# Edge-list loading and padding, the placement of the record writes, and the batch size of the edge scatter

A Trainium2 kernel in raw Bass, reviewed for correctness before it was run.

## The reference

~~~python
import numpy as np
import jax
import jax.numpy as jnp
def _softmax(x, axis=-1):
    return jax.nn.softmax(x, axis=axis)
def _gelu(x):
    return jax.nn.gelu(x, approximate=True)
def _silu(x):
    return jax.nn.silu(x)
def _sigmoid(x):
    return jax.nn.sigmoid(x)
def _layernorm(x, axis=-1, eps=1e-05):
    m = jnp.mean(x, axis=axis, keepdims=True)
    v = jnp.var(x, axis=axis, keepdims=True)
    return (x - m) / jnp.sqrt(v + eps)
def _scatter_add(tgt, idx, src, axis=0):
    return tgt.at[idx].add(src)
def _segment_sum(src, seg, n):
    return jax.ops.segment_sum(src, seg, n)
kernel_name = 'mk_gps_d1_gnn_r8_d37a01'
def setup_inputs(seed: int=0):
    np.random.seed(seed)
    _w = jnp.asarray
    def _rec_inputs():
        import jax
        import jax.numpy as jnp
        _gk = jax.random.key(seed)
        x = -0.0003713 + 1 * jax.random.normal(jax.random.fold_in(_gk, 1), (6250, 256), jnp.float32)
        src = jax.random.randint(jax.random.fold_in(_gk, 2), (100000,), 0, 6250, jnp.int32)
        dst = jnp.minimum((6250 * jax.random.uniform(jax.random.fold_in(_gk, 3), (100000,)) ** 2.0).astype(jnp.int32), 49999)
        _o = jnp.argsort(dst, stable=True)
        src = src[_o]
        dst = dst[_o]
        return (x, src, dst)
    x, src, dst = _rec_inputs()
    def _L0_gnn_setup():
        import jax, jax.numpy as jnp
        import numpy as np
        N = 6250
        E = 200000
        F_IN = 256
        F_OUT = 256
        ALPHA = 0.2
        key = jax.random.key(seed)
        ks = jax.random.split(key, 7)
        x = jax.random.normal(ks[0], (N, F_IN), dtype=jnp.float32)
        row = jax.random.randint(ks[1], (E,), 0, N, dtype=jnp.int32)
        col = jax.random.randint(ks[2], (E,), 0, N, dtype=jnp.int32)
        W_w = jax.random.normal(ks[3], (F_IN, F_OUT), dtype=jnp.float32) / np.sqrt(F_IN).astype(np.float32)
        W_b = jax.random.normal(ks[4], (F_OUT,), dtype=jnp.float32) * 0.01
        a_w = jax.random.normal(ks[5], (2 * F_OUT,), dtype=jnp.float32) / np.sqrt(2 * F_OUT).astype(np.float32)
        a_b = jax.random.normal(ks[6], (1,), dtype=jnp.float32) * 0.01
        return {'x': x, 'W_w': W_w, 'W_b': W_b, 'a_w': a_w, 'a_b': a_b, 'row': row, 'col': col}
    _L0_gnn_all = _L0_gnn_setup()
    _L0_gnn_in = {k: v for k, v in _L0_gnn_all.items() if k in ('W_w', 'W_b', 'a_w', 'a_b')}
    del _L0_gnn_all
    def _L0_mix_setup():
        import jax, jax.numpy as jnp
        import numpy as np
        NUM_HEADS = 8
        key = jax.random.key(seed)
        ks = jax.random.split(key, 5)
        B, N, C = (8, 2048, 256)
        x = jax.random.normal(ks[0], (B, N, C), dtype=jnp.float32)
        Wq = jax.random.normal(ks[1], (C, C), dtype=jnp.float32) * 0.02
        Wkv = jax.random.normal(ks[2], (2 * C, C), dtype=jnp.float32) * 0.02
        Wproj = jax.random.normal(ks[3], (C, C), dtype=jnp.float32) * 0.02
        bproj = jnp.zeros((C,), dtype=jnp.float32)
        return {'x': x, 'Wq': Wq, 'Wkv': Wkv, 'Wproj': Wproj, 'bproj': bproj}
    _L0_mix_all = _L0_mix_setup()
    _L0_mix_in = {k: v for k, v in _L0_mix_all.items() if k in ('Wq', 'Wkv', 'Wproj', 'bproj')}
    del _L0_mix_all
    def _L0_ffn_setup():
        import jax, jax.numpy as jnp
        import numpy as np
        NUM_EXPERTS = 8
        TOP_K = 2
        B, S, D = (8, 1024, 256)
        def _moe(tokens, router_w, w1, b1, w2, b2):
            N = tokens.shape[0]
            E = router_w.shape[0]
            logits = tokens.astype(jnp.float32) @ router_w.astype(jnp.float32).T
            probs = jax.nn.softmax(logits, axis=-1)
            rw, re = jax.lax.top_k(probs, TOP_K)
            if TOP_K > 1:
                rw = rw / jnp.maximum(rw.sum(-1, keepdims=True), 1e-12)
            rw = rw.astype(tokens.dtype)
            combine = jnp.zeros((N, E), tokens.dtype).at[jnp.arange(N)[:, None], re].set(rw)
            out = tokens
            for e in range(E):
                h = jax.nn.gelu(tokens @ w1[e] + b1[e], approximate=False)
                y = h @ w2[e] + b2[e]
                out = out + combine[:, e:e + 1] * y
            return out
        key = jax.random.key(seed)
        ks = jax.random.split(key, 4)
        scale = 1.0 / np.sqrt(D).astype(np.float32)
        return {'input_embeddings': jax.random.normal(ks[0], (B, S, D), jnp.float32), 'router_w': jax.random.normal(ks[1], (NUM_EXPERTS, D), jnp.float32) * scale, 'w1': jax.random.normal(ks[2], (NUM_EXPERTS, D, D), jnp.float32) * scale, 'b1': jnp.zeros((NUM_EXPERTS, D), jnp.float32), 'w2': jax.random.normal(ks[3], (NUM_EXPERTS, D, D), jnp.float32) * scale, 'b2': jnp.zeros((NUM_EXPERTS, D), jnp.float32)}
    _L0_ffn_all = _L0_ffn_setup()
    _L0_ffn_in = {k: v for k, v in _L0_ffn_all.items() if k in ('router_w', 'w1', 'b1', 'w2', 'b2')}
    del _L0_ffn_all
    return {'x': x, 'src': src, 'dst': dst, 'L0_gnn_W_w': _L0_gnn_in['W_w'], 'L0_gnn_W_b': _L0_gnn_in['W_b'], 'L0_gnn_a_w': _L0_gnn_in['a_w'], 'L0_gnn_a_b': _L0_gnn_in['a_b'], 'L0_mix_Wq': _L0_mix_in['Wq'], 'L0_mix_Wkv': _L0_mix_in['Wkv'], 'L0_mix_Wproj': _L0_mix_in['Wproj'], 'L0_mix_bproj': _L0_mix_in['bproj'], 'L0_ffn_router_w': _L0_ffn_in['router_w'], 'L0_ffn_w1': _L0_ffn_in['w1'], 'L0_ffn_b1': _L0_ffn_in['b1'], 'L0_ffn_w2': _L0_ffn_in['w2'], 'L0_ffn_b2': _L0_ffn_in['b2']}
def reference(x, src, dst, L0_gnn_W_w, L0_gnn_W_b, L0_gnn_a_w, L0_gnn_a_b, L0_mix_Wq, L0_mix_Wkv, L0_mix_Wproj, L0_mix_bproj, L0_ffn_router_w, L0_ffn_w1, L0_ffn_b1, L0_ffn_w2, L0_ffn_b2):
    import jax
    import jax.numpy as jnp
    def _L0_gnn_ref(x, W_w, W_b, a_w, a_b, row, col):
        import jax, jax.numpy as jnp
        import numpy as np
        N = 6250
        E = 200000
        F_IN = 256
        F_OUT = 256
        ALPHA = 0.2
        Wh = x @ W_w + W_b
        f_dst_part = Wh @ a_w[:F_OUT]
        f_row_part = Wh @ a_w[F_OUT:]
        e = f_dst_part[col] + f_row_part[row] + a_b[0]
        e = jnp.where(e > 0, e, ALPHA * e)
        m = jax.ops.segment_max(e, row, num_segments=N)
        ex = jnp.exp(e - m[row])
        denom = jax.ops.segment_sum(ex, row, num_segments=N)
        att = ex / denom[row]
        h_prime = jax.ops.segment_sum(att[:, None] * Wh[col], row, num_segments=N)
        return jax.nn.relu(h_prime)
    def _L0_mix_ref(x, Wq, Wkv, Wproj, bproj):
        import jax, jax.numpy as jnp
        import numpy as np
        NUM_HEADS = 8
        B, N, C = x.shape
        h = NUM_HEADS
        d = C // h
        q = jnp.einsum('bnc,oc->bno', x, Wq).reshape(B, N, h, d).transpose(0, 2, 1, 3)
        kv = jnp.einsum('bnc,oc->bno', x, Wkv).reshape(B, N, 2, h, d)
        k = kv[:, :, 0].transpose(0, 2, 1, 3)
        v = kv[:, :, 1].transpose(0, 2, 1, 3)
        q = jax.nn.elu(q) + 1.0
        k = jax.nn.elu(k) + 1.0
        k_sum = k.sum(axis=2)
        D_inv = 1.0 / jnp.maximum(jnp.einsum('bhnd,bhd->bhn', q, k_sum), 1e-06)
        context = jnp.einsum('bhnd,bhne->bhde', k, v)
        attn = jnp.einsum('bhnd,bhde->bhne', q, context) * D_inv[..., None]
        out = attn.transpose(0, 2, 1, 3).reshape(B, N, C)
        out = jnp.einsum('bnc,oc->bno', out, Wproj) + bproj
        return out
    def _L0_ffn_ref(input_embeddings, router_w, w1, b1, w2, b2):
        import jax, jax.numpy as jnp
        import numpy as np
        NUM_EXPERTS = 8
        TOP_K = 2
        B, S, D = (8, 1024, 256)
        def _moe(tokens, router_w, w1, b1, w2, b2):
            N = tokens.shape[0]
            E = router_w.shape[0]
            logits = tokens.astype(jnp.float32) @ router_w.astype(jnp.float32).T
            probs = jax.nn.softmax(logits, axis=-1)
            rw, re = jax.lax.top_k(probs, TOP_K)
            if TOP_K > 1:
                rw = rw / jnp.maximum(rw.sum(-1, keepdims=True), 1e-12)
            rw = rw.astype(tokens.dtype)
            combine = jnp.zeros((N, E), tokens.dtype).at[jnp.arange(N)[:, None], re].set(rw)
            out = tokens
            for e in range(E):
                h = jax.nn.gelu(tokens @ w1[e] + b1[e], approximate=False)
                y = h @ w2[e] + b2[e]
                out = out + combine[:, e:e + 1] * y
            return out
        b, s, d = input_embeddings.shape
        tokens = input_embeddings.reshape(b * s, d)
        return _moe(tokens, router_w, w1, b1, w2, b2).reshape(b, s, d)
    xn = _layernorm(x, axis=-1)
    x = x + _L0_gnn_ref(xn, L0_gnn_W_w, L0_gnn_W_b, L0_gnn_a_w, L0_gnn_a_b, src, dst) + _L0_mix_ref(xn[None], L0_mix_Wq, L0_mix_Wkv, L0_mix_Wproj, L0_mix_bproj)[0]
    x = x + _L0_ffn_ref(_layernorm(x, axis=-1)[None], L0_ffn_router_w, L0_ffn_w1, L0_ffn_b1, L0_ffn_w2, L0_ffn_b2)[0]
    return x
_drawn_inputs = setup_inputs
def setup_inputs(seed=0):
    import zlib
    import numpy as np
    out = dict(_drawn_inputs(seed))
    spreads = {'L0_mix_bproj': (0.0, 0.1), 'L0_ffn_b1': (0.0, 0.327), 'L0_ffn_b2': (0.0, 0.1)}
    factors = {'L0_gnn_W_b': 3.9, 'L0_mix_Wq': 8.0, 'L0_mix_Wkv': 8.0, 'L0_mix_Wproj': 8.0}
    for name, (base, spread) in spreads.items():
        noise = np.random.default_rng([zlib.crc32(name.encode()), seed]).standard_normal(out[name].shape)
        drawn = base * np.exp(spread * noise) if base else spread * noise
        out[name] = jnp.asarray(drawn.astype(out[name].dtype))
    for name, factor in factors.items():
        out[name] = (out[name] * factor).astype(out[name].dtype)
    return out
~~~

## The kernel before

This version passed the check below.

Parts that the change does not touch are left out, as marked.

~~~python
from contextlib import ExitStack
import concourse.bass as bass
from concourse import mybir
F32 = mybir.dt.float32
I32 = mybir.dt.int32
U16 = mybir.dt.uint16
BF16 = mybir.dt.bfloat16
F16 = mybir.dt.float16
ALU = mybir.AluOpType
ACT = mybir.ActivationFunctionType
AX = mybir.AxisListType
P = 128
ds = bass.ds
def graph_layer(nc, x, src, dst, W_w, W_b, a_w, a_b, Wq, Wkv, Wproj, bproj, router_w, w1, b1, w2, b2, out):
    N, D = x.shape
    E = src.shape[0]
    X = router_w.shape[0]
    H = 8
    DH = D // H
    ALPHA = 0.2
    W = -(-N // P)
    LAST = N - (W - 1) * P
    EC = -(-E // P)
    EFULL = E // EC
    EREST = E - EFULL * EC
    GT = 4
    GE = GT * P
    GR = 6
    NG = (E + (GE - 1) * W + W - 1) // GE
    NGL = (NG - GR) // GR
    T = NG * GT
    TP = T + -(-EC // P)
    SC = 16
    SH = SC // 2
    FIRST = 8 * SC
    U7 = max(u for u in range(1, 8) if W % u == 0)
    TW = D + 2
    MG = NG
    NB = 4
    FULL = (W - 1) // NB
    REST = W - FULL * NB
    NB = 4
    FULL = (W - 1) // NB
    REST = W - FULL * NB
    SV = 2
    table = nc.dram_tensor("table", [W * P, TW], F32).ap()
    binned = nc.dram_tensor("binned", [P * TP, 2], I32).ap()
    with ExitStack() as ctx:
        def sb(name, shape, dt=F32):
            return ctx.enter_context(nc.sbuf_tensor(name, shape, dt))
        def sem(name):
            return ctx.enter_context(nc.semaphore(name))
        xs = sb("xs", [P, W, D])
        work = sb("work", [P, W * TW])
        tab = work[:, :].rearrange("p (w c) -> p w c", w=W)
        tabh = work[:, :].bitcast(F16).rearrange("p (w c) -> p w c", w=W)
        place = [0]
        def part(*shape):
            n = 1
            for k in shape:
                n *= k
            a, place[0] = place[0], place[0] + n
            assert place[0] <= W * TW
            names = [f"d{k}" for k in range(len(shape))]
            v = work[:, a:a + n]
# ... lines 66 to 70 left out
        WE = X * 2 * D
# ... lines 72 to 85 left out
        onesh = big[0:33, free + X * D // 2:free + X * D // 2 + P // 2].bitcast(F16)
        assert free + X * D // 2 + P // 2 <= 2 * W * P
        wraw = big[:, 0:8 * D].rearrange("p (n c) -> p n c", n=8)
        b1r = big[0:X, 8 * D:9 * D]
# ... lines 90 to 107 left out
        epsc = sb("epsc", [P, 1])
        srci = part(EC).bitcast(I32)
        dsti = part(EC).bitcast(I32)
        rank = part(2, EC)
        posf = part(EC)
        winb = part(EC // 2).bitcast(BF16)
        maskb = part(2, EC // 2).bitcast(BF16)
        onebf = part(EC // 2).bitcast(BF16)
        slot = sb("slot", [P, EC], I32)
        lst = sb("lst", [P, TP, 2], I32)
        rec = lst[:, 0:EC, :]
        lst_f = lst[:, :, :].rearrange("p t c -> p (t c)").bitcast(F32)
        cnt = sb("cnt", [P, W])
# ... lines 121 to 163 left out
        G = part(GR, GT, TW)
        Gh = work[:, 0:GR * GT * TW].bitcast(F16).rearrange("p (r j c) -> p r j c", r=GR, j=GT)
        hot = part(GR, GT, P // 2).bitcast(F16)
        V = part(2, GT, P)
        OT = part(2, GT, P)
# ... lines 169 to 173 left out
        U = part(D + 1)
# ... lines 175 to 177 left out
        fdp = sb("fdp", [P, GR, GT])
        mloc = sb("mloc", [P, GR])
        mx = sb("mx", [P, GR])
        cc = sb("cc", [P, GR])
        pr = m4[:, :, GT + 2:GT + 4]
        gc = sb("gc", [P, GR])
        gg = sb("gg", [P, GR])
        s1 = sb("s1", [P, GR, GT])
        s2 = sb("s2", [P, GR, GT])
        s3 = sb("s3", [P, GR, GT])
        s4 = sb("s4", [P, GR, GT])
        w4 = sb("w4", [P, GR, GT])
        w4h = sb("w4h", [P, GR, GT], F16)
        w4l = sb("w4l", [P, GR, GT])
        dn = sb("dn", [P, 1])
        rd = sb("rd", [P, 1])
        x2 = (xn[:, :], wh[:, :])
        x2T = (xnT[:, :, :], prod[:, 0, :].rearrange("p (h c) -> p h c", h=2))
        norms = (0, 2, 3)
        lg, ex, sc, one1, one2 = (lst_f[:, n * W * X:(n + 1) * W * X].rearrange("p (w e) -> p w e", e=X)
                                  for n in range(5))
        comb = slot[:, 0:W * X].bitcast(F32).rearrange("p (w e) -> p w e", e=X)
        from_end = sb("from_end", [P, X])
        started = sb("started", [P, 6])
        none = sb("none", [P, 5])
        top, key, tot, rt = cnt, ntf, tend, base
        bank = [ctx.enter_context(nc.psum_tensor(f"bank{n}", [P, 512], F32)) for n in range(8)]
        loaded = {n: sem("loaded_" + n) for n in ("edges", "x", "raw", "weights", "experts", "list")}
        filled = sem("filled")
        consts = sem("consts")
        masks = sem("masks")
        blank = sem("blank")
        dv = sem("dv")
        counted, r_mask, r_scan, r_set = sem("counted"), sem("r_mask"), sem("r_scan"), sem("r_set")
        prefix, ntc_done, slot_done = sem("prefix"), sem("ntc_done"), sem("slot_done")
        staged = [sem(f"staged{i}") for i in range(2)]
        scattered = [sem(f"scattered{i}") for i in range(2)]
        wt_ps, wt_sb = sem("wt_ps"), sem("wt_sb")
        stat1, stat2, stat3, std_done, rstd_done = sem("stat1"), sem("stat2"), sem("stat3"), sem("std_done"), sem("rstd_done")
        n_xn, n_xt, n_xnT, n_wh, n_kv, n_q, n_tab, n_tab2, n_fd, n_hi, n_lo, n_kraw, n_kk, n_qraw, n_qT, n_ctx = (
            sem("n_" + k) for k in ("xn", "xt", "xnT", "wh", "kv", "q", "tab", "tab2", "fd", "hi", "lo", "kraw", "kk", "qraw", "qT",
                                    "ctx"))
        ctx_zero = sem("ctx_zero")
        table_out = sem("table_out")
        c_in, c_ps = sem("c_in"), sem("c_ps")
        tiles_in, meta_ps, meta_sb = sem("tiles_in"), sem("meta_ps"), sem("meta_sb")
        bd_done = sem("bd_done")
        a_qs, a_num, a_dm, a_di, a_att, a_at, a_attT, a_pj, a_mix, a_x = (
            sem("a_" + k) for k in ("qs", "num", "dm", "di", "att", "at", "attT", "pj", "mix", "x"))
        listed, carried = sem("listed"), sem("carried")
        rows_in = [sem(f"rows_in{i}") for i in range(GR)]
        (e_m4, e_fdp, e_hot, e_V, e_VT, e_ml, e_mx, e_cc, e_R, e_gc, e_gg, e_OT, e_EX, e_s1, e_s2,
         e_s3, e_s4, e_w4, e_w4l, e_Sl, e_S, e_A, e_U) = (sem("e_" + k) for k in (
             "m4", "fdp", "hot", "V", "VT", "ml", "mx", "cc", "R", "gc", "gg", "OT", "EX", "s1", "s2",
             "s3", "s4", "w4", "w4l", "Sl", "S", "A", "U"))
        f_dn, f_rd, f_hh, f_x = (sem("f_" + k) for k in ("dn", "rd", "hh", "x"))
        w_hi, w_lo, b_parts = sem("w_hi"), sem("w_lo"), sem("b_parts")
        m_st, m_ag0, m_ag, m_sd, m_rs, m_x2, m_x1, m_xt, m_xhi, m_xlo, m_lg, m_diff, m_ex, m_comb = (
            sem("m_" + k) for k in ("st", "ag0", "ag", "sd", "rs", "x2", "x1", "xt", "xhi", "xlo", "lg", "diff", "ex",
                                    "comb"))
        m_up, m_gelu, m_hi, m_lo, m_y, m_acc, m_out = (
            sem("m_" + k) for k in ("up", "gelu", "hi", "lo", "y", "acc", "out"))
        binned_p = binned.rearrange("(p t) c -> p t c", t=TP)
        assert MG <= 512
        turned, spreads, sums = (0, 6), (1, 7), (2, 3)
        def row(a, n):
            return a.rearrange("(a n) -> a n", a=1).to_broadcast([n, a.shape[0]])
        block = ctx.enter_context(nc.Block())
        @block.sync
        def _(sp):
            sp.wait_ge(filled, 2)
            a = EFULL // 16 * 16
            for arr, buf in ((src, srci), (dst, dsti)):
                sp.dma_start(buf[0:a, :], arr[0:a * EC].rearrange("(p c) -> p c", c=EC)).then_inc(loaded["edges"], 16)
                sp.dma_start(buf[a:EFULL, :], arr[a * EC:EFULL * EC].rearrange("(p c) -> p c", c=EC)
                             ).then_inc(loaded["edges"], 16)
                sp.dma_start(buf[EFULL:EFULL + 1, 0:EREST], arr[EFULL * EC:E].rearrange("(p c) -> p c", p=1)
                             ).then_inc(loaded["edges"], 16)
            sp.wait_ge(filled, 3)
            sp.dma_start(xs[:, 0:W - 1, :], x[0:(W - 1) * P, :].rearrange("(w p) c -> p w c", p=P)
                         ).then_inc(loaded["x"], 16)
            sp.dma_start(xs[0:LAST, W - 1, :], x[(W - 1) * P:N, :]).then_inc(loaded["x"], 16)
            sp.wait_ge(filled, 5)
            sp.dma_start(binned_p, lst[:, :, :]).then_inc(blank, 16)
            sp.dma_start(wraw[:, 0:2, :], Wq.rearrange("(h p) c -> p h c", p=P)).then_inc(loaded["raw"], 16)
            sp.dma_start(wraw[:, 2:6, :], Wkv.rearrange("(h p) c -> p h c", p=P)).then_inc(loaded["raw"], 16)
            sp.dma_start(wraw[:, 6:8, :], Wproj.rearrange("(h p) c -> p h c", p=P)).then_inc(loaded["raw"], 16)
            sp.dma_start(rws, router_w).then_inc(loaded["raw"], 16)
            sp.dma_start(b1r, b1).then_inc(loaded["raw"], 16)
            sp.dma_start(wws[:, :, :], W_w.rearrange("(h p) c -> p h c", p=P)).then_inc(loaded["weights"], 16)
            sp.dma_start(wbb[:, :], row(W_b, P)).then_inc(loaded["weights"], 16)
            sp.dma_start(adst[:, :], row(a_w[0:D], P)).then_inc(loaded["weights"], 16)
            sp.dma_start(asrc[:, :], row(a_w[D:2 * D], P)).then_inc(loaded["weights"], 16)
            sp.dma_start(abb[:, :], row(a_b, P)).then_inc(loaded["weights"], 16)
            sp.dma_start(bpb[:, :], row(bproj, P)).then_inc(loaded["weights"], 16)
            sp.wait_ge(n_fd, 2 * W)
            sp.wait_ge(n_hi, W)
            sp.wait_ge(n_lo, W)
            sp.dma_start(table.rearrange("(w p) c -> p w c", p=P), tab[:, :, :]).then_inc(table_out, 16)
            sp.wait_ge(a_qs, W)
            sp.dma_start(stagew_e, w1.rearrange("e (h p) f -> p e h f", p=P)).then_inc(loaded["experts"], 16)
            sp.wait_ge(w_hi, 1)
            sp.wait_ge(w_lo, 1)
            sp.dma_start(stagew_e, w2.rearrange("e (h p) f -> p e h f", p=P)).then_inc(loaded["experts"], 16)
            sp.wait_ge(w_hi, 2)
            sp.wait_ge(w_lo, 2)
            for n in (0, 32):
                sp.dma_start(stageb[n:n + 1, :], b2.rearrange("(a e) d -> a (e d)", a=1)
                             ).then_inc(loaded["experts"], 16)
            sp.wait_ge(scattered[0], 16 * (SH * (EC // SC) + min(SH, EC % SC)))
            sp.wait_ge(scattered[1], 16 * (SH * (EC // SC) + max(0, EC % SC - SH)))
            sp.dma_start(lst[:, :, :], binned_p).then_inc(loaded["list"], 16)
            def result(i, n):
                rows = ds(i * (NB * P), n * P)
                sp.dma_start(out[rows, :].rearrange("(w p) c -> p w c", p=P), xs[:, ds(i * NB, n), :]
                             ).then_inc(m_out, 16)
            with sp.Fori(0, FULL) as i:
                sp.wait_ge(m_acc, i * (NB * X) + (NB * X + NB))
                result(i, NB)
            sp.wait_ge(m_acc, FULL * NB * X + REST * X + NB)
            if REST > 1:
                result(FULL, REST - 1)
            sp.dma_start(out[(W - 1) * P:N, :], xs[0:LAST, W - 1, :]).then_inc(m_out, 16)
            sp.wait_ge(m_out, 16 * (FULL + min(REST, 2)))
        @block.gpsimd
        def _(pool):
            pool.memset(srci, (W + 1) * P).then_inc(filled, 1)
            pool.memset(dsti, 0).then_inc(filled, 1)
            pool.memset(xs[:, W - 1, :], 0.0).then_inc(filled, 1)
            pool.memset(lst[:, :, 0], 0).then_inc(filled, 1)
            pool.memset(lst[:, :, 1], -1).then_inc(filled, 1)
            pool.iota(posf, pattern=[[1, EC]], base=T * P, channel_multiplier=0,
                      allow_small_or_imprecise_dtypes=True).then_inc(consts, 1)
            pool.iota(iotap[:, :], pattern=[[1, P]], base=0, channel_multiplier=0,
                      allow_small_or_imprecise_dtypes=True).then_inc(consts, 1)
            pool.iota(iotab[:, :], pattern=[[1, P]], base=0, channel_multiplier=0,
                      allow_small_or_imprecise_dtypes=True).then_inc(consts, 1)
            pool.memset(onesf[:, :], 1.0).then_inc(consts, 1)
            pool.memset(onebf, 1.0).then_inc(consts, 1)
            pool.memset(before[:, :], 1.0).then_inc(masks, 1)
            pool.memset(ident[:, :], 0.0).then_inc(masks, 1)
            pool.memset(valid[:, :], 1.0).then_inc(masks, 1)
            pool.wait_ge(masks, 3)
            pool.affine_select(out=before[:, :], in_=before[:, :], compare_op=ALU.is_gt, fill=0.0, base=0,
                               pattern=[[1, P]], channel_multiplier=-1).then_inc(consts, 1)
            pool.affine_select(out=ident[:, :], in_=ident[:, :], compare_op=ALU.not_equal, fill=1.0, base=0,
                               pattern=[[-1, P]], channel_multiplier=1).then_inc(consts, 1)
            pool.affine_select(out=valid[:, W - 1:W], in_=valid[:, W - 1:W], compare_op=ALU.is_gt, fill=0.0,
                               base=LAST, pattern=[[0, 1]], channel_multiplier=-1).then_inc(consts, 1)
            pool.memset(kk[:, 0:P], 0.0).then_inc(consts, 1)
            pool.memset(epsc[:, :], 1e-5).then_inc(consts, 1)
            pool.iota(inw[:, :], pattern=[[1, MG]], base=0, channel_multiplier=0,
                      allow_small_or_imprecise_dtypes=True).then_inc(consts, 1)
            pool.iota(from_end[:, :], pattern=[[-1, X]], base=X, channel_multiplier=0,
                      allow_small_or_imprecise_dtypes=True).then_inc(consts, 1)
            pool.wait_ge(slot_done, 1)
            pool.wait_ge(blank, 16)
            def stage(c, n, b):
                pool.tensor_copy(sidx[:, b, 0:n], slot[:, c]).then_inc(staged[b], 1)
                pool.tensor_copy(srec[:, b, 0:n, :], rec[:, c, :]).then_inc(staged[b], 1)
            def scatter(b, n):
                pool.tensor_tensor(rest[:, :], iotap[:, 0:1], iotap[:, 0:1], ALU.add)
                for j in range(n):
                    pool.indirect_dma_start(binned, bass.IndirectOffsetOnAxis(ap=sidx[:, b, j:j + 1], axis=0),
                                            srec[:, b, j, :], None).then_inc(scattered[b], 16)
            for b in range(2):
                stage(slice(b * SH, (b + 1) * SH), SH, b)
                pool.wait_ge(staged[b], 2)
                scatter(b, SH)
            full = EC // SC
            for i0, i1 in ((1, FIRST // SC), (FIRST // SC, full)):
                with pool.Fori(i0, i1) as i:
                    for b in range(2):
                        pool.wait_ge(scattered[b], i * (16 * SH))
                        stage(ds(i * SC + b * SH, SH), SH, b)
                        pool.wait_ge(staged[b], i * 2 + 2)
                        scatter(b, SH)
                pool.wait_ge(slot_done, 2)
            for b in range(2):
                n = min(SH, EC - full * SC - b * SH)
                if n > 0:
                    pool.wait_ge(scattered[b], full * 16 * SH)
                    stage(slice(full * SC + b * SH, full * SC + b * SH + n), n, b)
                    pool.wait_ge(staged[b], full * 2 + 2)
                    scatter(b, n)
            pool.wait_ge(loaded["list"], 16)
            pool.wait_ge(table_out, 16)
            pool.wait_ge(c_in, 1)
            def gather(g, r):
                if not (isinstance(g, int) and g == 0):
                    pool.wait_ge(carried, g)
                pool.wait_ge(listed, g + 1)
                pool.tensor_tensor(carry[:, :], iotap[:, 0:1], iotap[:, 0:1], ALU.add).then_inc(carried, 1)
                for j in range(GT):
                    pool.indirect_dma_start(G[:, r, j, :], None, table,
                                            bass.IndirectOffsetOnAxis(ap=gidx[:, r, j:j + 1], axis=0)
                                            ).then_inc(rows_in[r], 16)
# ... lines 375 to 385 left out
        def _(act):
            for n, o in enumerate((wqT[:, :, 0:P], wqT[:, :, P:D], wkvT[:, :, 0:P], wkvT[:, :, P:2 * P],
                                   wkvT[:, :, 2 * P:3 * P], wkvT[:, :, 3 * P:4 * P], wpT[:, :, 0:P],
                                   wpT[:, :, P:D])):
# ... lines 390 to 437 left out
            for n in range(2):
                act.wait_ge(loaded["experts"], 16 * (n + 1))
                act.copy(wparts[2 * n], stagew_e).then_inc(w_hi, 1)
            act.wait_ge(loaded["list"], 16)
            act.copy(meta[:, :, 0:GT], lst[:, 0:MG * GT, 1].rearrange("p (g j) -> p g j", j=GT)).then_inc(meta_sb, 1)
            act.wait_ge(meta_sb, 2)
# ... lines 444 to 459 left out
            def exps(g):
# ... lines 461 to 463 left out
                act.activation(w4h[:, r, :], s4[:, r, :], ACT.Exp).then_inc(e_w4, 1)
            def weights(g, freed=True):
                r = g[1] % GR
                act.wait_ge(e_w4, g[0] + 1)
# ... lines 468 to 473 left out
            def change(g):
                r = g[1] % GR
                act.wait_ge(e_gc, g[0] + 1)
                act.activation(gg[:, r:r + 1], gc[:, r:r + 1], ACT.Exp, bias=m4[:, r, GT + 1:GT + 2]
                               ).then_inc(e_gg, 1)
            def neighbours(r, c):
                act.copy(gidx[:, r, :], lst[:, c, 0]).then_inc(listed, 1)
            def step(g, r, k, first=False, left=NG):
                if left > 3:
                    values((g + 3, r + 3), k)
                if left > 2:
                    one_hot_turned((g + 2, r + 2))
                if not (first and r < -1) and left > 1:
                    exps((g + 1, r + 1))
                if left > 2:
                    change((g + 2, r + 2))
                if not (first and r < 0):
                    if left > GR:
                        neighbours(r, slice((g + GR) * GT, (g + GR + 1) * GT) if first or left < NG else
                                   ds(g * GT + GR * GT, GT))
                    if left > 4:
                        group_data(g + 4, (r + 4) % GR, slice(g + 4, g + 5) if first or left < NG else ds(g + 4, 1))
                if not (first and r < -1) and left > 1:
                    weights((g + 1, r + 1), not (first and r < 1))
            for r in range(GR):
                neighbours(r, slice(r * GT, (r + 1) * GT))
            for g in range(4):
                group_data(g, g, slice(g, g + 1))
# ... lines 502 to 511 left out
            with act.Fori(0, W // U7) as i:
                for u in range(U7):
                    w = i * U7 + u
                    act.wait_ge(m_xt, w + 2)
                    act.wait_ge(m_xlo, w + (0 if u > 1 else 1))
                    act.wait_ge(m_lg, w + (0 if u > 1 else 1))
                    x2t = bank[norms[u % 3]][:, 0:D].rearrange("p (h c) -> p h c", h=2)
                    act.copy(x2p[0][:, :, ds(w * P, P)], x2t)
# ... lines 520 to 535 left out
            for e in range(X):
                act.wait_ge(m_y, 2 * NB + FULL * NB * X + (REST * (e - 1) if e else -NB))
                hidden(FULL * X + e, e % 2, e, REST)
        @block.tensor
        def _(pe):
            pe.wait_ge(consts, 12)
            pe.wait_ge(loaded["raw"], 16 * 5)
            for n in range(8):
                for h in range(2):
# ... lines 545 to 557 left out
            pe.matmul(bank[6][0:W, 0:1], before[0:W, 0:W], ntc[0:W, :], start=True, stop=True).then_inc(prefix, 1)
            pe.wait_ge(loaded["weights"], 16 * 6)
            for h in range(2):
                pe.matmul(bank[4 + h][:, 0:D + 1], kk[:, 0:P], wkvT[:, 0, 0:D + 1], start=True, stop=True)
# ... lines 562 to 639 left out
            def total(g, r, first):
                pe.wait_ge(e_S, g + 1)
                pe.wait_ge(e_Sl, g + 1)
                if not (first and r < 2):
                    pe.wait_ge(e_U, g - 1)
                b = r % 2
# ... lines 646 to 653 left out
            def step(g, r, first=False, left=NG):
                if not (first and r < 0):
                    total(g, r, first)
                if left > 3:
# ... lines 658 to 669 left out
            with pe.Fori(0, W // U7) as i:
                for u in range(U7 + 1):
                    w = i * U7 + u
                    if u < U7:
                        pe.wait_ge(m_x2, w + 1)
                        pe.wait_ge(m_xhi, w + (-1 if u > 2 else 1))
                        for h in range(2):
                            mm = pe.transpose(bank[norms[u % 3]][:, h * P:(h + 1) * P],
# ... lines 678 to 685 left out
            PAIRS = ((0, 0), (0, 1), (1, 0))
            def up(k, b, e, i, n):
                pe.wait_ge(m_gelu, k * 2 + 2)
                for f in range(2):
                    for h in range(2):
                        for m, (pw, px) in enumerate(PAIRS):
                            mm = pe.matmul(bank[4 + 2 * b + f][:, 0:n * P], w1p[pw][:, e, h, f * P:(f + 1) * P],
                                           x2p[px][:, h, ds(i * (NB * P), n * P)], start=(h + m == 0),
                                           stop=(h == 1 and m == 2))
                mm.then_inc(m_up, 1)
            def down(k, y, b, e, n):
                pe.wait_ge(m_lo, k + 2)
                for j in range(n):
                    pe.wait_ge(m_acc, y + (NB - (n if e else NB) + j + 1))
                    pe.matmul(bank[j][:, 0:D], onesh, b2p[:, e * D:(e + 1) * D], start=True, stop=False)
                    for f in range(2):
                        for m, (ph, pw) in enumerate(PAIRS):
                            mm = pe.matmul(bank[j][:, 0:D], hTp[ph][:, b, f, j * P:(j + 1) * P], w2p[pw][:, e, f, :],
                                           start=False, stop=(f == 1 and m == 2))
                    mm.then_inc(m_y, 1)
            def batch(i, n, after):
                for e in range(X):
                    if e + 1 < X:
                        up(i * X + (e + 1), (e + 1) % 2, e + 1, i, n)
                    elif after:
                        up(i * X + (e + 1), (e + 1) % 2, 0, i + 1, after)
                    down(i * X + e, i * (NB * X) + n * e, e % 2, e, n)
            pe.wait_ge(b_parts, 1)
            pe.wait_ge(m_xlo, W + 1)
            up(0, 0, 0, 0, NB)
            with pe.Fori(0, FULL - 1) as i:
                batch(i, NB, NB)
            batch(FULL - 1, NB, REST)
            batch(FULL, REST, 0)
        @block.vector
        def _(dve):
            steps = [0]
            def link(ins):
                steps[0] += 1
                ins.then_inc(dv, 1)
                dve.wait_ge(dv, steps[0])
            def pause():
                dve.memset(idle[:, :], 0.0)
            dve.wait_ge(loaded["edges"], 16 * 6)
            dve.wait_ge(consts, 5)
            link(dve.tensor_scalar(slot[:, :], srci, 7, None, ALU.logical_shift_right))
            link(dve.tensor_copy(winb, slot[:, :]))
            dve.wait_ge(blank, 16)
            link(dve.tensor_scalar(rec[:, :, 1], srci, P - 1, None, ALU.bitwise_and))
            link(dve.tensor_copy(rec[:, :, 0], dsti))
            with dve.Fori(0, W // U7) as i:
                for u in range(U7):
                    if u:
                        dve.wait_ge(counted, i * U7 + u)
                    dve.tensor_scalar(maskb[:, 0, :], winb, iotap[:, ds(i * U7 + u, 1)], None, ALU.is_equal, ALU.add,
                                      accum_out=cnt[:, ds(i * U7 + u, 1)]).then_inc(counted, 1)
                dve.wait_ge(counted, i * U7 + U7)
            dve.wait_ge(prefix, 1)
            link(dve.tensor_scalar(nti[:, :], bank[7][:, 64:64 + W], float(GE - 1), None, ALU.add))
            link(dve.tensor_scalar(nti[:, :], nti[:, :], GE.bit_length() - 1, None, ALU.logical_shift_right))
            link(dve.tensor_scalar(ntf[:, :], nti[:, :], 1.0, None, ALU.max))
            link(dve.tensor_scalar(ntci[0:W, :], bank[7][0:W, 128:129], float(GE - 1), None, ALU.add))
            link(dve.tensor_scalar(ntci[0:W, :], ntci[0:W, :], GE.bit_length() - 1, None, ALU.logical_shift_right))
            dve.tensor_scalar(ntc[0:W, :], ntci[0:W, :], 1.0, None, ALU.max).then_inc(ntc_done, 1)
            dve.wait_ge(ntc_done, 1)
            link(dve.tensor_tensor_scan(tend[:, :], onesf[:, 0:W], ntf[:, :], 0.0, ALU.mult, ALU.add))
            link(dve.tensor_copy(tendi[:, 0:W], tend[:, :]))
            link(dve.memset(tendi[:, W:W + 1], 0))
            link(dve.tensor_tensor(ntf[:, :], tend[:, :], ntf[:, :], ALU.subtract))
            link(dve.scalar_tensor_tensor(base[:, :], ntf[:, :], float(GE), bank[7][:, 0:W], ALU.mult, ALU.add))
            link(dve.tensor_scalar(base[:, :], base[:, :], -1.0, None, ALU.add))
            dve.memset(started[:, 5:6], 0.0).then_inc(r_set, 1)
            for q, (from_, to) in enumerate(((0, FIRST), (FIRST, EC))):
                cols = slice(from_, to)
                def mask(w, b):
                    dve.tensor_scalar(maskb[:, b, cols], winb[:, cols], iotap[:, ds(w, 1)], None, ALU.is_equal
                                      ).then_inc(r_mask, 1)
                with dve.Fori(0, W // U7) as i:
                    dve.wait_ge(r_set, i * U7 + (q * W + 1))
                    mask(i * U7, 0)
                    for u in range(U7):
                        w, b = i * U7 + u, u % 2
                        dve.wait_ge(r_mask, w + (q * W + 1))
                        dve.tensor_tensor_scan(rank[:, b, cols], onebf[:, cols], maskb[:, b, cols],
                                               base[:, ds(w, 1)], ALU.mult, ALU.add).then_inc(r_scan, 1)
# ... lines 771 to 779 left out
                link(dve.tensor_copy(slot[:, cols], posf[:, cols]))
                link(dve.tensor_scalar(srci[:, cols], slot[:, cols], P - 1, None, ALU.bitwise_and))
                link(dve.tensor_scalar(slot[:, cols], slot[:, cols], 7, None, ALU.logical_shift_right))
                dve.scalar_tensor_tensor(slot[:, cols], srci[:, cols], float(TP), slot[:, cols], ALU.mult, ALU.add
                                         ).then_inc(slot_done, 1)
            dve.wait_ge(prefix, 2)
            link(dve.tensor_copy(tsc[0:W, :], bank[6][0:W, 0:1]))
            link(dve.tensor_tensor(tec[0:W, :], tsc[0:W, :], ntc[0:W, :], ALU.add))
            dve.wait_ge(consts, 12)
            link(dve.tensor_scalar(stw[0:W, :], inw[0:W, :], tsc[0:W, :], None, ALU.is_ge))
            link(dve.scalar_tensor_tensor(stw[0:W, :], inw[0:W, :], tec[0:W, :], stw[0:W, :], ALU.is_lt, ALU.mult))
            link(dve.tensor_scalar(startw[0:W, :], inw[0:W, :], tsc[0:W, :], None, ALU.is_equal))
            link(dve.tensor_copy(inw[0:W, :], stw[0:W, :]))
            dve.wait_ge(loaded["x"], 32)
# ... lines 794 to 809 left out
            link(dve.memset(tabh[:, :, D + 1:D + 2], 0.0))
            dve.wait_ge(loaded["weights"], 16 * 6)
            def normed(i):
                dve.tensor_scalar(xn[:, :], xs[:, ds(i, 1), :].rearrange("p a c -> p (a c)"), mv[:, ds(i, 1), 0],
                                  rs[:, ds(i, 1)], ALU.subtract, ALU.mult).then_inc(n_xn, 1)
            def node(i, more=True):
# ... lines 816 to 820 left out
                dve.wait_ge(n_tab, i + 1)
                for n, a in enumerate((adst, asrc)):
                    dve.tensor_tensor(prod[:, n, :], wh[:, :], a[:, :], ALU.mult).then_inc(n_tab2, 1)
                dve.wait_ge(n_tab2, i * 2 + 1)
# ... lines 825 to 847 left out
            dve.wait_ge(c_ps, 2)
            link(dve.tensor_scalar(coff[:, :], bank[6][:, 0:1], 1.0, None, ALU.add))
            dve.wait_ge(c_ps, 3)
            dve.tensor_copy(frT[0:W, :], bank[7][0:W, 0:P]).then_inc(tiles_in, 1)
# ... lines 852 to 859 left out
            def attention(i):
                dve.wait_ge(a_num, i + 1)
                dve.tensor_scalar(dmx[:, :], bank[5][:, D:D + H], 1e-6, None, ALU.max).then_inc(a_dm, 1)
                dve.wait_ge(a_dm, i + 1)
                dve.reciprocal(dinv[:, :], dmx[:, :]).then_inc(a_di, 1)
# ... lines 865 to 881 left out
            for n in range(2):
                dve.wait_ge(loaded["experts"], 16 * (n + 1))
                dve.wait_ge(w_hi, n + 1)
                dve.tensor_tensor(wparts[2 * n + 1], stagew_e, wparts[2 * n], ALU.subtract).then_inc(w_lo, 1)
            dve.wait_ge(loaded["experts"], 16 * 4)
            link(dve.memset(b2p, 0.0))
            link(dve.tensor_copy(b2p[0:1, :], stageb[0:1, :]))
# ... lines 889 to 899 left out
            def one_hot(g, r, j):
                ins = dve.tensor_scalar(hot[:, r, j, :], iotab[:, :], m4[:, r, j:j + 1], None, ALU.is_equal)
                if j == GT - 1:
                    ins.then_inc(e_hot, 1)
# ... lines 904 to 923 left out
            def window_end(g):
                with dve.If(dve.snap(last_group) == g + 1):
                    w = dve.snap(window, min_val=0, max_val=W - 1)
                    dve.wait_ge(e_U, g + 1)
                    dve.tensor_scalar(dn[:, :], U[:, D:D + 1], 1e-30, None, ALU.max).then_inc(f_dn, 1)
                    dve.wait_ge(f_dn, w + 1)
                    dve.reciprocal(rd[:, :], dn[:, :]).then_inc(f_rd, 1)
# ... lines 931 to 958 left out
            def bounded(g, r):
                dve.wait_ge(e_s3, g + 1)
                dve.tensor_scalar(s4[:, r, :], s3[:, r, :], 0.0, None, ALU.min).then_inc(e_s4, 1)
            def second_part(g, r):
                dve.wait_ge(e_w4, g + 1)
                dve.tensor_tensor(w4l[:, r, :], w4[:, r, :], w4h[:, r, :], ALU.subtract).then_inc(e_w4l, 1)
            def weights(g, r, freed):
                dve.wait_ge(e_w4l, g + 1)
                if freed:
                    dve.wait_ge(e_A, g - 1)
                for j in range(GT):
                    ins = dve.tensor_scalar(Sp[1][:, r % 2, j, :], hot[:, r, j, :], w4l[:, r, j:j + 1], None,
                                            ALU.mult)
                ins.then_inc(e_Sl, 1)
            def step(g, r, first=False, left=NG):
                n, nr, s, sr, o, orr = g + 1, (r + 1) % GR, g + 2, (r + 2) % GR, g + 3, (r + 3) % GR
                scored = not (first and r < -1) and left > 1
                shifted = left > 2
                added = not (first and r < 1)
                if left > 3:
                    dve.wait_ge(e_m4, o + 1)
                    if not (first and r < 3):
                        dve.wait_ge(e_S, o - 5)
                        dve.wait_ge(e_Sl, o - 5)
                    for j in range(GT):
                        one_hot(o, orr, j)
                shift_steps = [largest, running, top_score, shift, shift_change] if shifted else []
                score_steps = [edge_sum, edge_score, less_shift, bounded] if scored else []
                for m in range(5):
# ... lines 988 to 1025 left out
            def norm(w, u):
                x_i = xs[:, ds(w, 1), :].rearrange("p a c -> p (a c)")
                dve.wait_ge(m_xt, w + (0 if u > 1 else 1))
                dve.wait_ge(m_x1, w + (0 if u > 1 else 1))
                dve.tensor_scalar(x2[u % 2], x_i, mv[:, ds(w, 1), 0], rs[:, ds(w, 1)], ALU.subtract, ALU.mult
                                  ).then_inc(m_x2, 1)
# ... lines 1032 to 1087 left out
            def add(y, i, e, n):
                for j in range(n):
                    dve.wait_ge(m_y, y + (2 * NB + j + 1))
                    dve.wait_ge(m_acc, y + (NB - (n if e else NB) + j + 1))
                    x_w = xs[:, ds(i * NB + j, 1), :].rearrange("p a c -> p (a c)")
                    dve.scalar_tensor_tensor(x_w, bank[j][:, 0:D], comb[:, ds(i * NB + j, 1), e], x_w,
# ... lines 1094 to 1107 left out
_INS = ['x', 'src', 'dst', 'L0_gnn_W_w', 'L0_gnn_W_b', 'L0_gnn_a_w', 'L0_gnn_a_b', 'L0_mix_Wq', 'L0_mix_Wkv',
        'L0_mix_Wproj', 'L0_mix_bproj', 'L0_ffn_router_w', 'L0_ffn_w1', 'L0_ffn_b1', 'L0_ffn_w2', 'L0_ffn_b2']
def kernel(**inputs):
# ... lines 1111 to 1116 left out
    for name in _INS:
        a = _np.ascontiguousarray(inputs[name])
        arrays[f"in_{name}_dram"] = a
        args.append(nc.dram_tensor(f"in_{name}_dram", a.shape, _mybir.dt.from_np(a.dtype), kind="ExternalInput").ap())
    shape = inputs['x'].shape
    args.append(nc.dram_tensor("out_dram", shape, _mybir.dt.float32, kind="ExternalOutput").ap())
# ... lines 1123 to 1125 left out
~~~

## The change

The change shortens the start of the kernel. Full-buffer fills of `srci` and `dsti` on GpSimd give way to two small VectorE memsets that cover the only corner that the edge loads leave unwritten. Source and destination loads get separate semaphores, so counting edges per window can begin once the sources are in, and the record writes move behind the counting loop. The scatter into `binned` now works in batches of 32 columns instead of 16, so twice as many indirect DMAs are in flight per round.

~~~diff
--- before.py
+++ after.py
@@ -22,18 +22,20 @@
     LAST = N - (W - 1) * P
     EC = -(-E // P)
     EFULL = E // EC
     EREST = E - EFULL * EC
+    assert EFULL == P - 1 and EREST > 0
+    FROM = P - 32
     GT = 4
     GE = GT * P
     GR = 6
     NG = (E + (GE - 1) * W + W - 1) // GE
     NGL = (NG - GR) // GR
     T = NG * GT
     TP = T + -(-EC // P)
-    SC = 16
+    SC = 32
     SH = SC // 2
-    FIRST = 8 * SC
+    FIRST = 4 * SC
     U7 = max(u for u in range(1, 8) if W % u == 0)
     TW = D + 2
     MG = NG
     NB = 4
@@ -201,10 +203,10 @@
         started = sb("started", [P, 6])
         none = sb("none", [P, 5])
         top, key, tot, rt = cnt, ntf, tend, base
         bank = [ctx.enter_context(nc.psum_tensor(f"bank{n}", [P, 512], F32)) for n in range(8)]
-        loaded = {n: sem("loaded_" + n) for n in ("edges", "x", "raw", "weights", "experts", "list")}
-        filled = sem("filled")
+        loaded = {n: sem("loaded_" + n) for n in ("edges", "neighbours", "x", "raw", "weights", "experts", "list")}
+        filled, padded = sem("filled"), sem("padded")
         consts = sem("consts")
         masks = sem("masks")
         blank = sem("blank")
         dv = sem("dv")
@@ -244,21 +246,22 @@
             return a.rearrange("(a n) -> a n", a=1).to_broadcast([n, a.shape[0]])
         block = ctx.enter_context(nc.Block())
         @block.sync
         def _(sp):
-            sp.wait_ge(filled, 2)
-            a = EFULL // 16 * 16
-            for arr, buf in ((src, srci), (dst, dsti)):
-                sp.dma_start(buf[0:a, :], arr[0:a * EC].rearrange("(p c) -> p c", c=EC)).then_inc(loaded["edges"], 16)
+            a = FROM
+            for n, (arr, buf) in enumerate(((src, srci), (dst, dsti))):
+                edges = loaded["edges" if n == 0 else "neighbours"]
+                sp.dma_start(buf[0:a, :], arr[0:a * EC].rearrange("(p c) -> p c", c=EC)).then_inc(edges, 16)
+                sp.wait_ge(padded, 2)
                 sp.dma_start(buf[a:EFULL, :], arr[a * EC:EFULL * EC].rearrange("(p c) -> p c", c=EC)
-                             ).then_inc(loaded["edges"], 16)
+                             ).then_inc(edges, 16)
                 sp.dma_start(buf[EFULL:EFULL + 1, 0:EREST], arr[EFULL * EC:E].rearrange("(p c) -> p c", p=1)
-                             ).then_inc(loaded["edges"], 16)
-            sp.wait_ge(filled, 3)
+                             ).then_inc(edges, 16)
+            sp.wait_ge(filled, 1)
             sp.dma_start(xs[:, 0:W - 1, :], x[0:(W - 1) * P, :].rearrange("(w p) c -> p w c", p=P)
                          ).then_inc(loaded["x"], 16)
             sp.dma_start(xs[0:LAST, W - 1, :], x[(W - 1) * P:N, :]).then_inc(loaded["x"], 16)
-            sp.wait_ge(filled, 5)
+            sp.wait_ge(filled, 3)
             sp.dma_start(binned_p, lst[:, :, :]).then_inc(blank, 16)
             sp.dma_start(wraw[:, 0:2, :], Wq.rearrange("(h p) c -> p h c", p=P)).then_inc(loaded["raw"], 16)
             sp.dma_start(wraw[:, 2:6, :], Wkv.rearrange("(h p) c -> p h c", p=P)).then_inc(loaded["raw"], 16)
             sp.dma_start(wraw[:, 6:8, :], Wproj.rearrange("(h p) c -> p h c", p=P)).then_inc(loaded["raw"], 16)
@@ -300,10 +303,8 @@
             sp.dma_start(out[(W - 1) * P:N, :], xs[0:LAST, W - 1, :]).then_inc(m_out, 16)
             sp.wait_ge(m_out, 16 * (FULL + min(REST, 2)))
         @block.gpsimd
         def _(pool):
-            pool.memset(srci, (W + 1) * P).then_inc(filled, 1)
-            pool.memset(dsti, 0).then_inc(filled, 1)
             pool.memset(xs[:, W - 1, :], 0.0).then_inc(filled, 1)
             pool.memset(lst[:, :, 0], 0).then_inc(filled, 1)
             pool.memset(lst[:, :, 1], -1).then_inc(filled, 1)
             pool.iota(posf, pattern=[[1, EC]], base=T * P, channel_multiplier=0,
@@ -725,22 +726,25 @@
                 ins.then_inc(dv, 1)
                 dve.wait_ge(dv, steps[0])
             def pause():
                 dve.memset(idle[:, :], 0.0)
-            dve.wait_ge(loaded["edges"], 16 * 6)
+            dve.memset(srci[FROM:P, EREST:EC], (W + 1) * P).then_inc(padded, 1)
+            dve.memset(dsti[FROM:P, EREST:EC], 0).then_inc(padded, 1)
+            dve.wait_ge(loaded["edges"], 16 * 3)
             dve.wait_ge(consts, 5)
             link(dve.tensor_scalar(slot[:, :], srci, 7, None, ALU.logical_shift_right))
             link(dve.tensor_copy(winb, slot[:, :]))
-            dve.wait_ge(blank, 16)
-            link(dve.tensor_scalar(rec[:, :, 1], srci, P - 1, None, ALU.bitwise_and))
-            link(dve.tensor_copy(rec[:, :, 0], dsti))
             with dve.Fori(0, W // U7) as i:
                 for u in range(U7):
                     if u:
                         dve.wait_ge(counted, i * U7 + u)
                     dve.tensor_scalar(maskb[:, 0, :], winb, iotap[:, ds(i * U7 + u, 1)], None, ALU.is_equal, ALU.add,
                                       accum_out=cnt[:, ds(i * U7 + u, 1)]).then_inc(counted, 1)
                 dve.wait_ge(counted, i * U7 + U7)
+            dve.wait_ge(blank, 16)
+            dve.wait_ge(loaded["neighbours"], 16 * 3)
+            link(dve.tensor_scalar(rec[:, :, 1], srci, P - 1, None, ALU.bitwise_and))
+            link(dve.tensor_copy(rec[:, :, 0], dsti))
             dve.wait_ge(prefix, 1)
             link(dve.tensor_scalar(nti[:, :], bank[7][:, 64:64 + W], float(GE - 1), None, ALU.add))
             link(dve.tensor_scalar(nti[:, :], nti[:, :], GE.bit_length() - 1, None, ALU.logical_shift_right))
             link(dve.tensor_scalar(ntf[:, :], nti[:, :], 1.0, None, ALU.max))
~~~

## The check

The check is the build for the chip, then a run in the instruction-level simulator with its race detector on. The run must end, and the outputs must be finite and agree with the reference within bounds. The ways it can end:

A. it passes
B. a data race: two accesses to the same memory (SBUF, PSUM or DRAM) that nothing orders, a PSUM bank conflict among them
C. a semaphore race: a wait that different increments can meet, or an increment or clear that is not ordered with a wait and can change what the wait sees
D. deadlock or hang: instructions wait on each other for ever, whether the build finds the cycle, the simulator stops, or the run times out
E. NaN or inf turns up in an output or on the way
F. wrong values: finite, but they differ from the reference by more than the check allows
G. a read of memory that was never written or still holds another tile's data, or an access out of bounds
H. the build refuses the kernel: no space, an operand or instruction that the hardware rules do not allow, or a check of the builder such as low-precision accumulation
I. the chip stops the program with an error

## The review, before the run

The sizes are N = 6250, W = 49, LAST = 106, E = 100000, EC = 782, EFULL = 127, EREST = 686. The new assert `EFULL == P - 1 and EREST > 0` holds, and FROM = 96.

**Coverage of `srci` and `dsti`.** The full memsets are gone, so every byte needs another writer.
- Partitions 0..95 come from the first DMA and 96..126 from the second, all columns.
- Partition 127 gets columns 0..685 from the third DMA.
- The memset `srci[FROM:P, EREST:EC]` writes columns 686..781 of partitions 96..127, so the tail of partition 127 is padded.
- Padding is still 6400, window 50, which matches no window in 0..48. A 32-partition access starting at 96 is legal.

**Ordering of padding and loads.** The first DMA of each array touches partitions 0..95 only, disjoint from the memsets. The second overwrites padded cells in 96..126 and follows `sp.wait_ge(padded, 2)`, which needs both increments. VectorE reads `srci` after `loaded["edges"]` reaches 48, exactly three DMAs. That closes the chain from memset through SP and DMA back to VectorE. `dsti` has the same chain through `loaded["neighbours"]`, also 48. No partial count can meet either wait.

**Deadlock at the start.** The memsets are VectorE's first instructions and wait on nothing, so SP always gets `padded`. SP issues all six edge loads before its first `filled` wait.

**`filled` renumbered.** GpSimd now increments it three times: the `xs` tail, then the two `lst` fills. SP waits for 1 before loading `xs` and for 3 before the blank store. Both fit the in-order increments.

**Moved record writes.** The counting loop reads `winb` and `iotap` and writes `maskb` and `cnt`. It touches neither `lst`, `srci` nor `dsti`. `srci` is next overwritten in the rank phase, after the record writes. `dve.wait_ge(blank, 16)` still protects the blank store's read of `lst`. Both writes go through `link`, so they are complete before `slot_done` lets GpSimd read `rec`. `link` counts in program order outside loops, so its `dv` thresholds remain consistent. PE's prefix work needs the counts, not the records.

**Scatter with SC = 32, SH = 16.** FIRST remains 128, so the slot phases are unchanged. The prologue covers columns 0..31. Trips 1..3 cover 32..127 under the first `slot_done`, and trips 4..23 cover 128..767 under the second. The tail has 14 columns: half 0 takes 14, half 1 gets n = -2 and is skipped.
- Reuse: trip i waits `scattered[b] >= 256*i`, all 16 DMAs of each earlier trip.
- `staged[b]` reaches 2 per batch, matching `i * 2 + 2` and 50 at the tail.
- Totals: half 0 issues 24*16 + 14 = 398 DMAs, so 6368. Half 1 issues 384, so 6144. SP's expressions give 6368 and 16*(384 + max(0, -2)) = 6144.

**In flight.** Up to 32 scatters of 128 rows may be outstanding, against 24 gathers later. By the DMA page's 16-engine split, that is roughly 256 data descriptors per engine plus completions, a modest load.

**Scatter targets and numerics.** Padding comes from one partition, so its default positions `T*P + c` are distinct and below `TP*P`. Edge order and arithmetic are unchanged.

**Least trust.** The declarations of `sidx` and `srec` are not shown. They must follow SH; if they do, they grow by 192 bytes per partition together and must still fit. A wait on the old `filled` or `edges` totals in an omitted part would hang. The shown consumers reach that data through `loaded["x"]`, `blank` and `slot_done`, so none is needed.

Chances: A 88%, B 3%, C 1%, D 3%, E 0.5%, F 1.5%, G 1%, H 1.5%, I 0.5%.

Forecast: A

## The result

The version passed the check.

## An earlier try

An earlier version of this change failed with a data race:

~~~text
RaceCondition: Serialization hazard (Pool instruction with Q7 core 0 writing SBUF partitions 96-111 then Pool instruction with Q7 core 6 writing SBUF partitions 96-111): the earlier instruction is Pool instruction #6 and engine Pool is only synchronized with Pool instructions through #4 when the current instruction issues; two Q7 cores both reading, or both writing, the same 16 SBUF partitions at the same time can corrupt data and hang the Pool engine (seen on trn2 hardware). Make the Pool engine wait for the earlier instruction's completion before it issues the current one.
Earlier instruction:
I-125 :  PL Memset out=[dt.int32@work_set+1215100:[[12642, 32], [1, 96]]] mode=Const constant=0  update:S[filled]++1
Current instruction:
I-126 :  PL Memset out=[dt.float32@xs_set+12288:[[12544, 128], [1, 256]]] mode=Const constant=0  update:S[filled]++1
~~~

From that version to this one:

~~~diff
--- before.py
+++ after.py
@@ -199,19 +199,19 @@
         lg, ex, sc, one1, one2 = (lst_f[:, n * W * X:(n + 1) * W * X].rearrange("p (w e) -> p w e", e=X)
                                   for n in range(5))
         comb = slot[:, 0:W * X].bitcast(F32).rearrange("p (w e) -> p w e", e=X)
         from_end = sb("from_end", [P, X])
         started = sb("started", [P, 6])
         none = sb("none", [P, 5])
         top, key, tot, rt = cnt, ntf, tend, base
         bank = [ctx.enter_context(nc.psum_tensor(f"bank{n}", [P, 512], F32)) for n in range(8)]
         loaded = {n: sem("loaded_" + n) for n in ("edges", "neighbours", "x", "raw", "weights", "experts", "list")}
-        filled = sem("filled")
+        filled, padded = sem("filled"), sem("padded")
         consts = sem("consts")
         masks = sem("masks")
         blank = sem("blank")
         dv = sem("dv")
         counted, r_mask, r_scan, r_set = sem("counted"), sem("r_mask"), sem("r_scan"), sem("r_set")
         prefix, ntc_done, slot_done = sem("prefix"), sem("ntc_done"), sem("slot_done")
         staged = [sem(f"staged{i}") for i in range(2)]
         scattered = [sem(f"scattered{i}") for i in range(2)]
         wt_ps, wt_sb = sem("wt_ps"), sem("wt_sb")
@@ -245,28 +245,28 @@
         def row(a, n):
             return a.rearrange("(a n) -> a n", a=1).to_broadcast([n, a.shape[0]])
         block = ctx.enter_context(nc.Block())
         @block.sync
         def _(sp):
             a = FROM
             for n, (arr, buf) in enumerate(((src, srci), (dst, dsti))):
                 edges = loaded["edges" if n == 0 else "neighbours"]
                 sp.dma_start(buf[0:a, :], arr[0:a * EC].rearrange("(p c) -> p c", c=EC)).then_inc(edges, 16)
-                sp.wait_ge(filled, 2)
+                sp.wait_ge(padded, 2)
                 sp.dma_start(buf[a:EFULL, :], arr[a * EC:EFULL * EC].rearrange("(p c) -> p c", c=EC)
                              ).then_inc(edges, 16)
                 sp.dma_start(buf[EFULL:EFULL + 1, 0:EREST], arr[EFULL * EC:E].rearrange("(p c) -> p c", p=1)
                              ).then_inc(edges, 16)
-            sp.wait_ge(filled, 3)
+            sp.wait_ge(filled, 1)
             sp.dma_start(xs[:, 0:W - 1, :], x[0:(W - 1) * P, :].rearrange("(w p) c -> p w c", p=P)
                          ).then_inc(loaded["x"], 16)
             sp.dma_start(xs[0:LAST, W - 1, :], x[(W - 1) * P:N, :]).then_inc(loaded["x"], 16)
-            sp.wait_ge(filled, 5)
+            sp.wait_ge(filled, 3)
             sp.dma_start(binned_p, lst[:, :, :]).then_inc(blank, 16)
             sp.dma_start(wraw[:, 0:2, :], Wq.rearrange("(h p) c -> p h c", p=P)).then_inc(loaded["raw"], 16)
             sp.dma_start(wraw[:, 2:6, :], Wkv.rearrange("(h p) c -> p h c", p=P)).then_inc(loaded["raw"], 16)
             sp.dma_start(wraw[:, 6:8, :], Wproj.rearrange("(h p) c -> p h c", p=P)).then_inc(loaded["raw"], 16)
             sp.dma_start(rws, router_w).then_inc(loaded["raw"], 16)
             sp.dma_start(b1r, b1).then_inc(loaded["raw"], 16)
             sp.dma_start(wws[:, :, :], W_w.rearrange("(h p) c -> p h c", p=P)).then_inc(loaded["weights"], 16)
             sp.dma_start(wbb[:, :], row(W_b, P)).then_inc(loaded["weights"], 16)
             sp.dma_start(adst[:, :], row(a_w[0:D], P)).then_inc(loaded["weights"], 16)
@@ -298,20 +298,18 @@
                 sp.wait_ge(m_acc, i * (NB * X) + (NB * X + NB))
                 result(i, NB)
             sp.wait_ge(m_acc, FULL * NB * X + REST * X + NB)
             if REST > 1:
                 result(FULL, REST - 1)
             sp.dma_start(out[(W - 1) * P:N, :], xs[0:LAST, W - 1, :]).then_inc(m_out, 16)
             sp.wait_ge(m_out, 16 * (FULL + min(REST, 2)))
         @block.gpsimd
         def _(pool):
-            pool.memset(srci[FROM:P, EREST:EC], (W + 1) * P).then_inc(filled, 1)
-            pool.memset(dsti[FROM:P, EREST:EC], 0).then_inc(filled, 1)
             pool.memset(xs[:, W - 1, :], 0.0).then_inc(filled, 1)
             pool.memset(lst[:, :, 0], 0).then_inc(filled, 1)
             pool.memset(lst[:, :, 1], -1).then_inc(filled, 1)
             pool.iota(posf, pattern=[[1, EC]], base=T * P, channel_multiplier=0,
                       allow_small_or_imprecise_dtypes=True).then_inc(consts, 1)
             pool.iota(iotap[:, :], pattern=[[1, P]], base=0, channel_multiplier=0,
                       allow_small_or_imprecise_dtypes=True).then_inc(consts, 1)
             pool.iota(iotab[:, :], pattern=[[1, P]], base=0, channel_multiplier=0,
                       allow_small_or_imprecise_dtypes=True).then_inc(consts, 1)
@@ -723,18 +721,20 @@
         @block.vector
         def _(dve):
             steps = [0]
             def link(ins):
                 steps[0] += 1
                 ins.then_inc(dv, 1)
                 dve.wait_ge(dv, steps[0])
             def pause():
                 dve.memset(idle[:, :], 0.0)
+            dve.memset(srci[FROM:P, EREST:EC], (W + 1) * P).then_inc(padded, 1)
+            dve.memset(dsti[FROM:P, EREST:EC], 0).then_inc(padded, 1)
             dve.wait_ge(loaded["edges"], 16 * 3)
             dve.wait_ge(consts, 5)
             link(dve.tensor_scalar(slot[:, :], srci, 7, None, ALU.logical_shift_right))
             link(dve.tensor_copy(winb, slot[:, :]))
             with dve.Fori(0, W // U7) as i:
                 for u in range(U7):
                     if u:
                         dve.wait_ge(counted, i * U7 + u)
                     dve.tensor_scalar(maskb[:, 0, :], winb, iotap[:, ds(i * U7 + u, 1)], None, ALU.is_equal, ALU.add,
~~~

## Which parts matter

Each of these was run through the same check:

- the change without its part at lines 248 to 256 (from `sp.wait_ge(filled, 2)`) of the kernel before: failed with a data race ("RaceCondition: Single-core race (core 0) / WRITE(work) without proper synchronization with prior op WRITE(work) which is DVE instruction #1, but this WRITE is only synchronized with DVE instructions through #0. The current op is SDMA packets on HWDGE queue of SP (qSPDynamicHW) engines 0,1,2,3,4,5,6,7,8,9,10,11,12,13,14,15 (#0 on engine 0). / Prior Instruction I-3955 : DVE Memset out=[dt.int32@work_set+1214318:[[12642, 32], [1, 96]]] mode=Const constant=6400  update:S[padded]++1")
- the change without its part at lines 260 to 305 (from `sp.wait_ge(filled, 5)`) of the kernel before: failed with a data race ("RaceCondition: Single-core race (core 0) / WRITE(work) without proper synchronization with prior op WRITE(work) which is Pool instruction #5, but this WRITE is only synchronized with Pool instructions through #4. The current op is SDMA packets on HWDGE queue of SP (qSPDynamicHW) engines 0,1,2,3,4,5,6,7,8,9,10,11,12,13,14,15 (#0 on engine 0). / Prior Instruction I-124 :  PL Memset out=[dt.int32@work_set:[[12642, 128], [1, 782]]] mode=Const constant=6400  update:S[filled]++1")
- the change without its part at lines 729 to 729 (from `dve.wait_ge(loaded["edges"], 16 * 6)`) of the kernel before: deadlocked ("DeadlockException: Deadlock detected! / simulate(): machine quiescent with 50 timeline(s) still parked — deadlock: /   core 0 I-146: parked on SemWait { wait: SyncWait { sync_type: semaphore, id: 119, ant_name: Some("slot_done"), wait_mode: sem_ge_imm, wait_value: Some(1), wait_reg: None }, receive_overhead_ns: 8 }")

## Why

The check passed, so the question is what holds the riskier places together.

**Which engine pads.** The earlier try put the same two corner memsets on GpSimd and failed before any value mattered. The tool named Pool instruction #6, a memset of 32 partitions, followed by the `xs` memset over 128 partitions.

By the message, partitions 96-111 were written by Q7 core 0 in the first and by core 6 in the second. GpSimd was synchronized only through #4. The two outputs lie in different tensors (`work_set` and `xs_set`), so the hazard was two cores on the same partitions, not shared bytes.

This version issues the memsets from VectorE, with their own semaphore: `dve.memset(srci[FROM:P, EREST:EC], (W + 1) * P).then_inc(padded, 1)`. The next GpSimd fills, of `xs` and `lst`, all span 128 partitions. A completion wait between the two Pool instructions is the tool's own remedy; not run here.

**Padding against the loads.** The memsets write partitions 96..127, columns 686..781. The first load of each array stops at partition 95. The second covers 96..126 and follows `sp.wait_ge(padded, 2)`.

With the old SP part restored, the split is `EFULL // 16 * 16` = 112. The first load then reaches into the padded rows with no `padded` wait. That run raced: an SP DMA against DVE instruction #1, the memset of 6400.

**Removal of the full fills.** SP no longer waits on `filled` before the edge loads. With the GpSimd fills kept, the run raced: an SP DMA against Pool instruction #5, the full memset of 6400. Removing the fills and removing that wait belong together. The renumbered waits, 1 and 3, match three remaining increments.

**Counts on VectorE.** `dve.wait_ge(loaded["edges"], 16 * 3)` equals the three source loads. The run without this part kept the opening wait at 96 and had no memsets. In code order, VectorE's first wait precedes all its work. SP's `padded` wait comes after its first source load and before its second.

Nothing raised `padded`, so SP stopped there and VectorE could never see its count. The tool names a timeline parked on `slot_done`, where GpSimd waits for later VectorE work; that is downstream. The part bundles the memsets and the changed count, so the run does not separate them.

**Moved record writes.** `dve.wait_ge(blank, 16)` still precedes the writes into `lst`, and `dve.wait_ge(loaded["neighbours"], 16 * 3)` precedes the read of `dsti`. The counting loop shown writes only `maskb` and `cnt`. `srci` is overwritten later, in the rank phase. Dropping the `neighbours` wait was not run.

**Larger batches.** FIRST stays 128, since 4 * 32 equals 8 * 16. Trip i waits for 256 * i, the full count of all earlier batches in that half. The tail is 14 columns in half 0 and none in half 1. The totals are 6368 and 6144, which SP's two waits evaluate to.

**Not settled.** The batch size and the moved record writes were not left out separately. The sizing of `sidx` and `srec` is not shown; the pass says only that they built and raised no complaint. No run shown gives a time.

## On a chip

The pass leaves open whether up to 32 outstanding indirect scatters of 128 rows fit the Pool queue's descriptor space, against 16 before and 24 in the later gathers. "Debugging Trainium Hangs" in the Trainium skill lists too many descriptors for the SBUF carveout as a cause of hangs. Nothing shown says that the simulator models that limit.

## The review in hindsight

The forecast was right. The deciding step was to follow each cell of `srci` to its writers and then close the chain from the VectorE memset through `padded`, SP's second load and the 48 count back to VectorE. Two of the runs with a part left out break that chain, by a race and by a deadlock. The `filled` renumbering was also counted correctly.

Two points went unexamined. The review took the memsets' engine as given: "A 32-partition access starting at 96 is legal." It did not ask why the padding left GpSimd, though the same memsets failed there. That bore on no fault in this version, but it is the hazard that the earlier try met.

It also called 32 outstanding scatters "a modest load" without comparing that with any ring capacity. The simulator's pass does not confirm that remark.

## What to carry to other kernels

When a GpSimd fill is narrowed to a partition range that does not start at 0, check which Q7 cores serve it against those serving the neighbouring Pool instructions. The detector refused two unsynchronized ones that put different cores on the same partitions, though their tensors differed. When a fill moves to another engine, move the wait of every DMA that overwrites it, and recount both the old semaphore and the new one. When a load's semaphore is split in two, check that each reader is ordered after the full count of every half it reads.
